# A change to a kernel

A Trainium2 kernel in raw Bass. Each change is traced through the code before it is run; then its result is given, and at the end why.

## The inputs

From the reference program:

~~~python
kernel_name = 'mk_adaln_ffn_d2_seqx_r4_0ea196'
~~~

The reference program's inputs, by name, type and shape:

~~~text
x: float32 [8, 512, 256]
itok_B_0_8: int32 [8]
itok_B_0_7: int32 [8]
L0_cond_W1: float32 [10, 256, 64]
L0_cond_b1: float32 [10, 64]
L0_cond_W2: float32 [10, 64, 256]
L0_cond_b2: float32 [10, 256]
L0_cond_gamma: float32 [10, 256]
L0_cond_beta: float32 [10, 256]
L0_ffn_W1: float32 [1024, 256]
L0_ffn_b1: float32 [1024]
L0_ffn_W2: float32 [256, 1024]
L0_ffn_b2: float32 [256]
L1_cond_weight: float32 [8, 256, 256]
L1_cond_bias: float32 [8, 256]
L1_ffn_w1: float32 [1024, 256]
L1_ffn_conv_w: float32 [1024, 1, 3]
L1_ffn_conv_b: float32 [1024]
L1_ffn_w2: float32 [256, 1024]
~~~

## The kernel

This version passes the check below. Parts that the changes do not touch are left out, as marked.

~~~python
from contextlib import ExitStack
import numpy as np
import concourse.bass as bass
from concourse import mybir
ALU = mybir.AluOpType
ACT = mybir.ActivationFunctionType
AX_X = mybir.AxisListType.X
F32 = mybir.dt.float32
F16 = mybir.dt.float16
BF16 = mybir.dt.bfloat16
I32 = mybir.dt.int32
U16 = mybir.dt.uint16
P = 128
OFFSET = 1536.0
ROUND = float(3 << 22) + 0x6600
QMAX = 127.0
INTEGER = float(3 << 22)
CODE = 128.0
UNIT = 2.0 ** -24
QEPS = 1e-5
LN_EPS = 1e-5
def build_program(nc, t):
    B, S, D = t["x"].shape
    H = t["w1a"].shape[1]
    A = t["cw1"].shape[2]
    L = t["cw1"].shape[0]
    NS = t["cwl1"].shape[0]
    KD = D // P
    KH = H // P
    TB = S // P
    PAIRS = B * TB // 2
    NW = float(H * D)
    assert TB == 4 and KD == 2 and KH == 8 and S == 512 and A == 64 and B % 2 == 0
    with ExitStack() as ctx:
        def sb(name, shape, dt=F32):
            return ctx.enter_context(nc.sbuf_tensor(name, shape, dt))
        def sem(name):
            return ctx.enter_context(nc.semaphore(name))
        def sems(name, n):
            return [sem(f"{name}{k}") for k in range(n)]
        def wait(eng, s, n):
            if isinstance(n, int) and n <= 0:
                return
            eng.wait_ge(s, n)
        psum = ctx.enter_context(nc.psum_tensor("banks", [P, 8, 512], F32))
        def bank(k, n=1):
            return psum[:, k, :] if n == 1 else psum[:, k:k + n, :]
        def bank16(k, dt):
            return psum[:, k, :].bitcast(dt)
        id32 = sb("id32", [P, P])
        id16 = sb("id16", [P, P], F16)
        idb = sb("idb", [P, P], BF16)
        ones = sb("ones", [P, P])
# ... lines 54 to 61 left out
        wsum = sb("wsum", [P, 4])
        tiny = sb("tiny", [P, 1])
        ws = sb("ws", [P, 4])
# ... lines 65 to 71 left out
        w_up0 = tern[0][:, :].rearrange("p (k h) -> p k h", k=KD)
        w_dn0 = tern[1][:, :].rearrange("p (k d) -> p k d", k=KH)
        w_up1 = tern[2][:, :].rearrange("p (k h) -> p k h", k=KD)
        w_dn1 = tern[3][:, :].rearrange("p (k d) -> p k d", k=KH)
        x2T = sb("x2T", [P, TB, KD, P])
        xT = [sb("xT", [P, KD, S]), x2T[:, :, :, :].rearrange("p a k c -> p (a k c)").rearrange("p (k s) -> p k s", k=KD)]
# ... lines 78 to 85 stand in the diff
        xx = [sb("xx", [P, 2, D]), dqb[0][:, :].rearrange("p (a d) -> p a d", a=2)]
        sums = [sb(f"sums{k}", [P, 2]) for k in range(2)]
        nmean = [sb(f"nmean{k}", [P, 2]) for k in range(2)]
        ssq = [sb(f"ssq{k}", [P, 2]) for k in range(2)]
        squares_out = [sb(f"squares{k}", [P, D], BF16)[:, :] for k in range(4)]
        vare = [sb(f"vare{k}", [P, 2]) for k in range(2)]
        rstd = [sb(f"rstd{k}", [P, 2]) for k in range(2)]
        zg = sb("zg", [P, 2, D])
# ... lines 94 to 108 left out
        r1 = [sb(f"r1_{k}", [P, H], U16) for k in range(TB)]
        q1T = [sb(f"q1T{k}", [P, KH, P], BF16) for k in range(TB)]
        b1row, b1rest = g1[1], g1[0]
# ... lines 112 to 119 stand in the diff
        s_ones = sem("s_ones")
        s_hone = sem("s_hone")
        s_raw = sems("s_raw", 4)
        s_wsum = sem("s_wsum")
        s_wtot = sem("s_wtot")
        s_wsc = sem("s_wsc")
        s_low = sem("s_low")
        s_tern = sems("s_tern", 4)
# ... lines 128 to 130 left out
        s_ldid = sem("s_ldid")
        s_ldb2 = sem("s_ldb2")
        s_ids = sem("s_ids")
        s_ldT = sems("s_ldT", 2)
# ... lines 135 to 141 stand in the diff
        s_xx = sem("s_xx")
        s_nmean = sems("s_nmean", PAIR)
        s_ssq = sem("s_ssq")
        s_vare = sem("s_vare")
        s_rstd = sem("s_rstd")
        s_zg = sem("s_zg")
        s_z = sem("s_z")
# ... lines 149 to 153 left out
        s_split = sems("s_split", 3)
        s_qc = sem("s_qc")
        s_zT = sem("s_zT")
        s_qT = sem("s_qT")
# ... lines 158 to 164 left out
        s_r1 = sems("s_r1", TB)
        s_q1T = sems("s_q1T", TB)
# ... lines 167 to 193 left out
        s2 = [sb(f"s2_{k}", [P, 1]) for k in range(2)]
        qs2 = [sb(f"qs2_{k}", [P, 1]) for k in range(2)]
        dq2 = [sb(f"dq2_{k}", [P, 1]) for k in range(TB)]
# ... lines 197 to 205 stand in the diff
        s_tabz = sem("s_tabz")
        s_ldtab = sem("s_ldtab")
        s_subj = sem("s_subj")
        s_table = sem("s_table")
        p_dq2 = sem("p_dq2")
        p_xT = sems("p_xT", 2)
        p_xTe = sems("p_xTe", 2)
        p_lin = sems("p_lin", 2)
        p_y = sems("p_y", 2)
# ... lines 215 to 218 left out
        p_ry = sems("p_ry", 2)
        p_yT = sem("p_yT")
        p_yTe = sem("p_yTe")
        p_bc = sem("p_bc")
        p_bce = sem("p_bce")
# ... lines 224 to 231 left out
        p_cT = sems("p_cT", TB)
        p_silu = sems("p_silu", TB)
        p_am2 = sem("p_am2")
        p_s2 = sem("p_s2")
        p_qs2 = sems("p_qs2", TB)
        p_r2 = sems("p_r2", TB)
        p_q2T = sems("p_q2T", TB)
        p_dn = sems("p_dn", TB)
        p_o = sems("p_o", TB)
        p_st = sems("p_st", 2)
        def item(ap, n):
            return ap[bass.ds(n, 1)].squeeze(0)
        def on(op, b, *k):
            if 0 <= b < B:
                op(b, *k)
        def later(op, b):
            if b > 0:
                on(op, b)
# ... lines 250 to 254 left out
        def pair(b, p):
            return PAIR * b + p + 1
# ... lines 257 to 267 left out
        xT_tiles = t["xT"].rearrange("(k p) (b s) -> b p k s", p=P, b=B)
# ... lines 269 to 273 left out
        def _(sp):
            sp.dma_start(ids_sb[:, 0:B], t["ids0"]).then_inc(s_ids, 16)
            def language(b):
                return sp.value_load(ids_sb[0:1, bass.ds(b, 1)], min_val=0, max_val=L - 1)
            def load_adapter_weights(b):
                par = b % 2
                wait(sp, s_hmm, b - 1)
                wait(sp, s_relu, b - 1)
                lang = language(b)
                sp.dma_start(cw1[par][:, :, :], item(cw1_all, lang)).then_inc(s_ldT[par], 16)
                sp.dma_start(cb1[par][:, :], item(t["cb1"], lang)).then_inc(s_ldcb[par], 16)
            def load_second(b):
                par = b % 2
                lang = language(b)
# ... lines 288 to 302 stand in the diff
                    .then_inc(s_raw[n], 16)
            def transpose1(b, j):
                sp.wait_ge(s_r1[j], b + 1)
                wait(sp, s_dn, tile(b - 1, j))
                sp.dma_start_transpose(q1T[j][:, :, :].bitcast(U16), r1[j][:, :]).then_inc(s_q1T[j], 16)
            def slot1(s):
                on(transpose1, s - 4, 0)
                later(load_adapter_weights, s)
# ... lines 311 to 317 stand in the diff
            def load2(b):
                par = b % 2
                if b == 0:
                    sp.wait_ge(s_ids, 32)
                subj = sp.value_load(ids_sb[0:1, bass.ds(b + B, 1)], min_val=0, max_val=NS - 1)
                wait(sp, p_lin[1], b - 1)
                sp.dma_start(wl1[par][:, :, :], item(wl_all, subj)).then_inc(p_ldw[par], 16)
            def transpose2(b, k):
                sp.wait_ge(p_r2[k], b + 1)
                if b == 0 and k < 2:
                    sp.wait_ge(s_dn, tile(B - 1, k))
                if k >= 2:
                    sp.wait_ge(p_dn[k - 2], b + 1)
                else:
                    wait(sp, p_dn[k + 2], b)
                sp.dma_start_transpose(q2T[k % 2][:, :, :], r2[k % 2][:, :]).then_inc(p_q2T[k], 16)
            def store2(b, k):
                sp.wait_ge(p_o[k], b + 1)
                sp.dma_start(out_tiles[b, k], tokens(b)[:, k, :]).then_inc(p_st[k % 2], 16)
# ... lines 337 to 346 left out
            def load_ids():
                sp.dma_start(ids_sb[:, B:2 * B], t["ids1"]).then_inc(s_ids, 16)
            def load_table():
                sp.wait_ge(s_tabz, 1)
                for r in (32, 64, 96):
                    sp.dma_start(table32[r:r + NS, :], t["bl1"]).then_inc(s_ldtab, 16)
            def load_taps():
                sp.dma_start(taps[:, :, :], t["taps"].rearrange("(k p) j -> p k j", p=P)).then_inc(s_const, 16)
                sp.dma_start(convb[:, :], t["convb"]).then_inc(s_const, 16)
            def load_first_rows():
                sp.dma_start(xT[0][:, :, :], xT_tiles[0]).then_inc(s_ldT[0], 16)
                sp.wait_ge(s_ids, 16)
# ... lines 359 to 370 stand in the diff
                transpose1(6, 1); transpose1(6, 2); transpose1(6, 3); load2(2); transpose1(7, 0)
                transpose1(7, 1); transpose1(7, 2); load2(3); transpose1(7, 3); transpose2(0, 0)
            run(opening, slot1, closing, slot2)
            sp.wait_ge(p_st[0], 32 * B)
            sp.wait_ge(p_st[1], 32 * B)
        @block.scalar
        def _(act):
            act.dma_start(raw[0].rearrange("p (k h) -> p k h", k=KD),
                          t["w1a"].rearrange("(k p) h -> p k h", p=P)).then_inc(s_raw[0], 16)
            act.dma_start(id32[:, :], t["ident"]).then_inc(s_ldid, 16)
# ... lines 381 to 385 left out
            act.dma_start(b2f[:, :], t["b2a"].to_broadcast([P, D])).then_inc(s_ldb2, 16)
            act.wait_ge(s_ones, 1)
            act.activation(tiny[:, :], ones[:, 0:1], ACT.Gelu)
            def scaled_weights(n):
                act.wait_ge(s_wsc, 2 * n + 2)
                act.activation(raw[n], raw[n], ACT.Copy, scale=iws[:, n:n + 1], bias=INTEGER).then_inc(s_wround, 1)
            def ternary(n):
                act.wait_ge(s_wclip, n)
                act.activation(tern[n][:, :], raw[n], ACT.Copy, bias=-INTEGER).then_inc(s_tern[n], 1)
            def identities():
                act.wait_ge(s_ldid, 16)
                act.activation(id16[:, :], id32[:, :], ACT.Copy)
                act.activation(idb[:, :], id32[:, :], ACT.Copy).then_inc(s_ident, 1)
            def weight_sum(n):
                act.wait_ge(s_raw[n], 16)
                wait(act, s_wsum, n)
                act.activation(junk, raw[n], ACT.Abs, accum_out=wsum[:, n:n + 1]).then_inc(s_wsum, 1)
            def bias_leading():
                act.wait_ge(s_wsc, 2)
                act.wait_ge(s_ldb1, 48)
                act.activation(bias9b[:, :], b1row[:, :], ACT.Copy, scale=iws[:, 0:1]).then_inc(s_b1, 1)
                act.wait_ge(s_b1, 1)
                act.activation(b1row[:, :], b1row[:, :], ACT.Copy, scale=iws[:, 0:1]).then_inc(s_b1, 1)
            def bias_middle():
                act.wait_ge(s_b1, 3)
                act.activation(bias9b[64:P, :], b1rest[64:P, :], ACT.Copy).then_inc(s_b1, 1)
            def load_rows(b):
                par = b % 2
                wait(act, s_hmm, b - 1)
                act.dma_start(xT[par][:, :, :], xT_tiles[b]).then_inc(s_ldT[par], 16)
            def load_tokens(b):
                par = b % 2
                wait(act, s_xx, pair(b - 2, 1))
                act.dma_start(tokens(b), x_tiles[b]).then_inc(s_ldx[par], 16)
            def adapter_hidden(b):
# ... lines 421 to 428 stand in the diff
                for k in range(2):
                    ins = act.activation(squares_out[2 * p + k], xx[p][:, k, :], ACT.Square, bias=nmean[p][:, k:k + 1],
                                         accum_out=ssq[p][:, k:k + 1])
                ins.then_inc(s_ssq, 1)
            def round_z(b, p):
                act.wait_ge(s_qsz, pair(b, p))
                wait(act, s_zT, pair(b, p - 1))
                for k in range(2):
                    ins = act.activation(rz[:, k, :], z[p][:, k, :], ACT.Copy, scale=qsz[p][:, k:k + 1], bias=ROUND)
                ins.then_inc(s_rz, 1)
            def untranspose_z(b, p):
# ... lines 440 to 443 left out
                act.activation(qcT[p][:, :, :].rearrange("p a c -> p (a c)"),
                               bank16(BANK_QT, BF16)[:, 512:768], ACT.Copy).then_inc(s_qT, 1)
# ... lines 446 to 452 left out
            def round1(b, j):
                act.wait_ge(s_qs1, tile(b, j))
                wait(act, s_q1T[j], 16 * b)
                act.activation(r1[j][:, :], g1[j % 2][:, :], ACT.Copy, scale=qs1[j % 2][:, 0:1],
                               bias=CODE).then_inc(s_r1[j], 1)
# ... lines 458 to 472 left out
            def lead(b, k):
                act.wait_ge(p_xT[k], b + 1)
                wait(act, p_lin[k], b)
                act.activation(x2T[:, 2 * k:2 * k + 2, :, :].rearrange("p a k c -> p (a k c)"),
                               bank(bank_x(b)), ACT.Copy).then_inc(p_xTe[k], 1)
            def evacuate(b, k):
                act.wait_ge(p_lin[k], b + 1)
                wait(act, p_ry[k], b)
                act.activation(y[:, 2 * k:2 * k + 2, :], bank(bank_y(b)).rearrange("p (a d) -> p a d", a=2),
                               ACT.Copy).then_inc(p_y[k], 1)
            def lead_q(b):
                act.wait_ge(p_yT, b + 1)
                wait(act, p_up, KH * (b - 1))
                act.activation(yT[b % 2][:, :, :], bank16(bank_y(b), F16).rearrange("p (k s) -> p k s", k=KD),
                               ACT.Copy, bias=-OFFSET).then_inc(p_yTe, 1)
            def lead_scales(b):
                act.wait_ge(p_bc, b + 1)
                if b == 0:
                    act.wait_ge(s_zg, PAIRS)
                    act.wait_ge(s_ssq, PAIRS)
                wait(act, p_a, KH * (b - 1))
                act.activation(dqb[b % 2][:, :], bank(bank_x(b)), ACT.Copy).then_inc(p_bce, 1)
# ... lines 495 to 502 left out
            def silu(b, k):
                act.wait_ge(p_cT[k], b + 1)
                if b == 0 and k < 2:
                    act.wait_ge(s_r1[k + 2], B)
                wait(act, p_r2[(k + 2) % TB], b + 1 if k >= 2 else b)
                act.activation(g2[k % 2][:, :], bank(BANK_C, 2), ACT.Silu).then_inc(p_silu[k], 1)
            def round2(b, k):
                act.wait_ge(p_qs2[k], b + 1)
                if b == 0 and k < 2:
                    act.wait_ge(s_q1T[k], 16 * B)
# ... lines 513 to 516 left out
                act.activation(r2[k % 2][:, :], g2[k % 2][:, :], ACT.Copy, scale=qs2[k % 2][:, 0:1],
                               bias=CODE).then_inc(p_r2[k], 1)
            def slot2(s):
# ... lines 520 to 536 left out
                on(last_tap, s - 1, 3)
                on(silu, s - 2, 0)
                on(last_tap, s - 1, 4)
# ... lines 540 to 546 stand in the diff
                gelu(0, 1); untranspose_z(0, 1); squares(2, 0); ternary(1); squares(2, 1); gelu(0, 2)
                round_z(1, 0); adapter_hidden(3); load_rows(4); gelu(0, 3); untranspose_z(1, 0); weight_sum(3)
                scaled_weights(2); round_z(1, 1); load_tokens(4); gelu(1, 0); gelu(1, 1); squares(3, 0)
                squares(3, 1); untranspose_z(1, 1); adapter_hidden(4); round_z(2, 0); scaled_weights(3)
                gelu(1, 2); gelu(1, 3); untranspose_z(2, 0); round_z(2, 1); load_rows(5); ternary(2)
                load_tokens(5); gelu(2, 0); gelu(2, 1); untranspose_z(2, 1); squares(4, 0); round_z(3, 0)
                gelu(2, 2); ternary(3)
# ... lines 554 to 558 left out
                lead(2, 0); last_tap(0, 6); last_tap(0, 7); last_tap(1, 0); evacuate(2, 0); lead(2, 1)
                last_tap(1, 1); last_tap(1, 2); last_tap(1, 3); evacuate(2, 1); last_tap(1, 4); silu(0, 0)
            run(opening, slot1, closing, slot2)
# ... lines 562 to 567 stand in the diff
            pool.memset(table32[:, :], 0.0).then_inc(s_tabz, 1)
            pool.memset(qc[:, :, :, :], 0.0)
            def clipped_weights(n):
# ... lines 571 to 575 left out
            def bias_table():
                pool.wait_ge(s_ldid, 16)
                pool.tensor_tensor(subjects[:, :], id32[:, 32:32 + NS], id32[:, 64:64 + NS], ALU.add).then_inc(s_subj, 1)
                pool.wait_ge(s_subj, 1)
                pool.tensor_tensor(subjects[:, :], subjects[:, :], id32[:, 96:96 + NS], ALU.add).then_inc(s_subj, 1)
# ... lines 581 to 589 left out
            def negative_mean(b, p):
                pool.wait_ge(s_xx, pair(b, p))
                wait(pool, s_ssq, pair(b - 1, p))
                wait(pool, s_zg, pair(b - 1, p))
                pool.tensor_scalar(nmean[p][:, :], sums[p][:, :], -1.0 / D, 0.0, ALU.mult, ALU.add) \
                    .then_inc(s_nmean[p], 1)
            def inverse_deviation(b, p):
                pool.wait_ge(s_ssq, pair(b, p))
                wait(pool, s_z, pair(b - 1, p))
# ... lines 599 to 602 left out
            def residual(b, p):
# ... lines 604 to 606 left out
                pool.wait_ge(s_xx, pair(b, p))
                pool.tensor_tensor(xs[:, n, :, :], xs[:, n, :, :],
                                   b2f[:, :].unsqueeze(1).to_broadcast([P, 2, D]), ALU.add).then_inc(s_xb, 1)
            def split_scales(b, p):
# ... lines 611 to 613 left out
                pool.tensor_copy(parts[0], qsz[p][:, :].unsqueeze(2).to_broadcast([P, 2, 3])).then_inc(s_split[0], 1)
# ... lines 615 to 617 left out
                pool.tensor_copy(parts[1], qsr1[:, :].unsqueeze(2).to_broadcast([P, 2, 3])).then_inc(s_split[2], 1)
                pool.wait_ge(s_split[2], pair(b, p))
                pool.tensor_tensor(parts[2], qsr1[:, :].unsqueeze(2).to_broadcast([P, 2, 3]),
                                   qc[:, :, 1:2, 1].to_broadcast([P, 2, 3]), ALU.subtract).then_inc(s_qc, 1)
            def scale_of_up1(b, p):
                if b == 0:
                    pool.wait_ge(s_wsc, 1)
                pool.wait_ge(s_sz, pair(b, p))
                wait(pool, s_gelu, tile(b - 1, 2 * p + 1))
                pool.tensor_scalar(dqz[p][:, :], sz[p], ws[:, 0:1], 0.0, ALU.mult, ALU.add).then_inc(s_dqz, 1)
# ... lines 628 to 632 left out
            def scale_of_down1(b, j):
                if b == 0:
                    pool.wait_ge(s_wsc, 3)
# ... lines 636 to 639 left out
            def column_sums(n):
# ... lines 641 to 643 left out
                pool.tensor_tensor(colpart[:, :, :], w[:, 0:4, :], w[:, 4:8, :], ALU.add).then_inc(s_colpart, 1)
# ... lines 645 to 648 left out
                pool.tensor_tensor(colsum[n][:, :], colpart[:, 0, :], colpart[:, 1, :], ALU.add).then_inc(s_colsum, 1)
            def round_y(b, k):
                wait(pool, p_yT, b)
                pool.wait_ge(p_qsy, b + 1)
                for j in (2 * k, 2 * k + 1):
                    ins = pool.tensor_scalar(ry[:, j, :], y[:, j, :], qsy[:, j:j + 1], ROUND, ALU.mult, ALU.add)
# ... lines 655 to 664 left out
            def middle_tap(b, f):
# ... lines 666 to 671 left out
                pool.tensor_scalar(mid[f // 2 % 2][:, f % 2, :], apad[:, f, 1:S + 1], taps[:, f, 1:2],
                                   convb[:, f:f + 1], ALU.mult, ALU.add).then_inc(p_mid, 1)
            def tap_sum(b, q):
# ... lines 675 to 677 left out
                pool.tensor_tensor(c[:, 2 * q:2 * q + 2, :], c[:, 2 * q:2 * q + 2, :],
                                   mid[q % 2][:, :, :], ALU.add).then_inc(p_sum, 1)
            def round2(b, k):
# ... lines 681 to 685 left out
                pool.tensor_scalar(r2[k % 2][:, :], g2[k % 2][:, :], qs2[k % 2][:, 0:1], CODE,
                                   ALU.mult, ALU.add).then_inc(p_r2[k], 1)
# ... lines 688 to 751 left out
                scale_of_down(0, 0); tap_sum(1, 1); middle_tap(1, 4); middle_tap(1, 5); middle_tap(1, 6)
                middle_tap(1, 7); tap_sum(1, 2); tap_sum(1, 3)
            run(opening, slot1, closing, slot2)
# ... lines 755 to 763 stand in the diff
                dve.tensor_scalar(nthr[:, n:n + 1], ws[:, n:n + 1], -0.5, None, ALU.mult)
                dve.reciprocal(iws[:, n:n + 1], ws[:, n:n + 1]).then_inc(s_wsc, 1)
            def ternary(n):
                dve.wait_ge(s_wsc, 2 * n + 2)
                dve.wait_ge(s_raw[n], 16)
                dve.tensor_scalar(lowb, raw[n], nthr[:, n:n + 1], None, ALU.is_lt).then_inc(s_low, 1)
                dve.wait_ge(s_low, n + 1)
                dve.scalar_tensor_tensor(out=tern[n][:, :], in0=raw[n], scalar=thr[:, n:n + 1],
                                         in1=lowb, op0=ALU.is_gt, op1=ALU.subtract).then_inc(s_tern[n], 1)
# ... lines 773 to 775 left out
            def add_adapted(b, p):
                dve.wait_ge(s_admm, pair(b, p))
                dve.wait_ge(s_ldx[b % 2], 16 * (b // 2 + 1))
                wait(dve, s_zg, pair(b - 1, p))
                wait(dve, s_ssq, pair(b - 1, p))
                for k in range(2):
                    ins = dve.scalar_tensor_tensor(out=xx[p][:, k, :], in0=bank(BANK_AD)[:, k * D:(k + 1) * D],
                                                   scalar=1.0, in1=xs[:, PAIR * b + p, k, :], op0=ALU.mult,
                                                   op1=ALU.add, accum_out=sums[p][:, k:k + 1])
# ... lines 785 to 795 stand in the diff
                dve.wait_ge(s_rstd, pair(b, p))
# ... lines 797 to 803 stand in the diff
                dve.tensor_reduce(amz[p], z[p][:, :, :], AX_X, ALU.max, apply_absolute_value=True) \
                    .then_inc(s_amz, 1)
            def scale_z(b, p):
                dve.wait_ge(s_amz, pair(b, p))
                wait(dve, s_dqz, pair(b - 1, p))
                dve.tensor_scalar(sz[p], amz[p], QEPS, 1.0 / QMAX, ALU.max, ALU.mult).then_inc(s_sz, 1)
# ... lines 810 to 827 left out
            def final1(b, j):
# ... lines 829 to 832 left out
                dve.scalar_tensor_tensor(out=xs[:, PAIR * b + p, k, :], in0=bank(BANK_DN)[:, k * D:(k + 1) * D],
                                         scalar=dq1[j][:, 0:1], in1=xs[:, PAIR * b + p, k, :],
                                         op0=ALU.mult, op1=ALU.add).then_inc(s_x1, 1)
# ... lines 836 to 843 left out
            def scale_y(b):
                wait(dve, p_dqy, b)
                dve.wait_ge(p_amy, b + 1)
                dve.tensor_scalar(sy, amy, QEPS, 1.0 / QMAX, ALU.max, ALU.mult).then_inc(p_sy, 1)
# ... lines 848 to 852 left out
            def dequant(b, f):
                dve.wait_ge(p_up, KH * b + f + 1)
                dve.wait_ge(p_bce, b + 1)
# ... lines 856 to 858 left out
            def first_tap(b, f):
# ... lines 860 to 862 left out
                dve.scalar_tensor_tensor(out=conv[b % 2][:, f, :], in0=apad[:, f, 0:S],
                                         scalar=taps[:, f, 0:1], in1=bank(BANK_U[(KH * b + f) % 3]),
                                         op0=ALU.mult, op1=ALU.add).then_inc(p_first, 1)
# ... lines 866 to 879 left out
            def final2(b, k):
                dve.wait_ge(p_dn[k], b + 1)
                dve.wait_ge(p_dq2, TB * b + k + 1)
                dve.scalar_tensor_tensor(out=tokens(b)[:, k, :], in0=bank(BANK_D2)[:, (k % 2) * D:(k % 2 + 1) * D],
                                         scalar=dq2[k][:, 0:1], in1=tokens(b)[:, k, :],
                                         op0=ALU.mult, op1=ALU.add).then_inc(p_o[k], 1)
# ... lines 886 to 914 left out
            def slot2(s):
# ... lines 916 to 945 left out
                on(first_tap, s, 0)
                on(first_tap, s, 1)
                on(absmax2, s - 2, 3)
# ... lines 949 to 955 stand in the diff
                absmax1(0, 0); inverse_z(1, 0); scale1(0, 0); absmax1(0, 1); inverse1(0, 0); add_adapted(2, 1)
                weight_scale(2); normalise(1, 1); scale1(0, 1); absmax_z(1, 1); inverse1(0, 1); centre(2, 0)
                scale_z(1, 1); absmax1(0, 2); normalise(2, 0); inverse_z(1, 1); absmax1(0, 3); scale1(0, 2)
                absmax_z(2, 0); add_adapted(3, 0); inverse1(0, 2); centre(2, 1); scale_z(2, 0); scale1(0, 3)
                add_adapted(3, 1); inverse1(0, 3); final1(0, 0); normalise(2, 1); inverse_z(2, 0); absmax1(1, 0)
                weight_scale(3); absmax1(1, 1); scale1(1, 0); final1(0, 1); inverse1(1, 0); absmax_z(2, 1)
                scale1(1, 1); centre(3, 0); final1(0, 2); inverse1(1, 1); scale_z(2, 1); normalise(3, 0)
# ... lines 963 to 984 left out
        @block.tensor
        def _(pe):
            pe.wait_ge(s_ones, 1)
# ... lines 988 to 1011 stand in the diff
                par = b % 2
                pe.wait_ge(s_relu, b + 1)
                pe.wait_ge(s_ldw2[par], 32 * (b // 2 + 1))
                wait(pe, s_xx, pair(b, p - 1))
                for k in range(2):
                    c = (2 * p + k) * P
                    ins = pe.matmul(bank(BANK_AD)[:, k * D:(k + 1) * D], hT[:, c:c + P], cw2[par][:, :],
                                    start=True, stop=True)
                ins.then_inc(s_admm, 1)
            def transpose_z(b, p):
                if b == 0:
                    pe.wait_ge(s_ident, 2)
                pe.wait_ge(s_rz, pair(b, p))
                pe.wait_ge(s_qc, pair(b, p))
                wait(pe, s_qT, pair(b, p - 1))
                r16 = rz[:, :, :].bitcast(F16)
                for k in range(2):
                    for c in range(KD):
                        pe.transpose(bank16(BANK_QT, F16)[:, (k * KD + c) * P:(k * KD + c + 1) * P],
                                     r16[:, k, 2 * c * P:2 * (c + 1) * P:2], id16[:, :])
                for k in range(2):
                    ins = pe.transpose(bank16(BANK_QT, BF16)[:, 512 + k * P:512 + (k + 1) * P],
                                       qc[:, k, :, :].rearrange("p i j -> p (i j)"), idb[:, :])
                ins.then_inc(s_zT, 1)
            def up1(b, j):
                p, k = j // 2, j % 2
                if b == 0:
                    pe.wait_ge(s_tern[0], 1)
                    pe.wait_ge(s_b1, 5)
                    pe.wait_ge(s_wsc, 4)
                pe.wait_ge(s_qT, pair(b, p))
                wait(pe, s_gelu, tile(b, j - 2))
                for m in range(2):
                    o = bank(BANK_UP + 2 * k + m)
                    for c in range(KD):
                        pe.matmul(o, qT[p][:, k, c, :], w_up0[:, c, m * 512:(m + 1) * 512], start=(c == 0), stop=False)
                    ins = pe.matmul(o, qcT[p][:, k, :], bias9b[:, m * 512:(m + 1) * 512], start=False, stop=True)
                ins.then_inc(s_up, 1)
            def down1(b, j):
                k = j % 2
                if b == 0:
                    pe.wait_ge(s_tern[1], 1)
                    pe.wait_ge(s_uncode, 1)
                    pe.wait_ge(s_colsum, 1)
                pe.wait_ge(s_q1T[j], 16 * (b + 1))
                wait(pe, s_x1, tile(b, j - 1))
                o = bank(BANK_DN)[:, k * D:(k + 1) * D]
                for c in range(KH):
                    pe.matmul(o, q1T[j][:, c, :].bitcast(F16), w_dn0[:, c, :], start=(c == 0), stop=False)
                ins = pe.matmul(o, uncode[:, :], colsum[1][:, :], start=False, stop=True)
                ins.then_inc(s_dn, 1)
            def slot1(s):
# ... lines 1064 to 1066 left out
                once(s, B, transpose_x, 0, 0)
                on(adapter_out, s, 0)
                on(down1, s - 4, 3)
                once(s, B, transpose_x, 0, 1)
                on(up1, s - 2, 0)
                on(down1, s - 3, 0)
# ... lines 1073 to 1078 stand in the diff
            def transpose_x(b, k):
# ... lines 1080 to 1089 stand in the diff
                    for j in range(KD):
                        c = (a * KD + j) * P
                        ins = pe.transpose(bank(bank_x(b))[:, c:c + P], tokens(b)[:, 2 * k + a, j * P:(j + 1) * P],
                                           id32[:, :])
                ins.then_inc(p_xT[k], 1)
            def linear(b, k):
                par = b % 2
                pe.wait_ge(p_xTe[k], b + 1)
# ... lines 1098 to 1106 stand in the diff
                if b == 0 and k == 0:
                    pe.wait_ge(s_ids, 32)
                    pe.wait_ge(s_subj, 2)
                    pe.wait_ge(s_table, 4)
                subj = pe.value_load(ids_sb[0:1, bass.ds(b + B, 1)], min_val=0, max_val=NS - 1)
                for a in range(2):
                    for j in range(KD):
                        pe.matmul(bank(bank_y(b))[:, a * D:(a + 1) * D], x2T[:, 2 * k + a, j, :],
                                        wl1[par][:, j, :], start=(j == 0), stop=False)
                    ins = pe.matmul(bank(bank_y(b))[:, a * D:(a + 1) * D],
                                    subjects[:, bass.ds(subj, 1)].to_broadcast([P, P]), table[:, :],
                                    start=False, stop=True)
                ins.then_inc(p_lin[k], 1)
            def transpose_y(b):
# ... lines 1121 to 1124 left out
                for k in range(TB):
                    for j in range(KD):
                        c = (j * TB + k) * P
                        ins = pe.transpose(bank16(bank_y(b), F16)[:, c:c + P],
                                           r16[:, k, 2 * j * P:2 * (j + 1) * P:2], id16[:, :])
                ins.then_inc(p_yT, 1)
            def spread_scales(b):
                pe.wait_ge(p_dqy, b + 1)
                pe.wait_ge(p_xTe[1], b + 1)
                for k in range(TB):
                    ins = pe.transpose(bank(bank_x(b))[:, k * P:(k + 1) * P],
                                       dqy[:, k:k + 1].to_broadcast([P, P]), id32[:, :])
                ins.then_inc(p_bc, 1)
            def up(b, f):
                if b == 0 and f == 0:
                    pe.wait_ge(s_gelu, tile(B - 1, TB - 2))
# ... lines 1141 to 1148 stand in the diff
                                    yT[b % 2][:, k, :], start=(k == 0), stop=(k == KD - 1))
                ins.then_inc(p_up, 1)
            def transpose_conv(b, k):
                if k == 0:
                    pe.wait_ge(p_sum, TB * b + TB)
                    if b == 0:
                        pe.wait_ge(s_gelu, tile(B - 1, TB - 1))
# ... lines 1156 to 1158 left out
                for f in range(KH):
                    ins = pe.transpose(bank(BANK_C + f // KT)[:, (f % KT) * P:(f % KT + 1) * P],
                                       conv[b % 2][:, f, k * P:(k + 1) * P], id32[:, :])
                ins.then_inc(p_cT[k], 1)
            def down2(b, k):
                if b == 0 and k == 0:
                    pe.wait_ge(s_x1, tile(B - 1, TB - 1))
# ... lines 1166 to 1174 left out
                ins = pe.matmul(o, uncode[:, :], colsum[3][:, :], start=False, stop=True)
                ins.then_inc(p_dn[k], 1)
            def slot2(s):
# ... lines 1178 to 1194 left out
                on(down2, s - 3, 2)
                on(transpose_conv, s - 2, 2)
                on(spread_scales, s)
# ... lines 1198 to 1210 stand in the diff
                up1(7, 1); transpose_z(7, 1); spread_scales(0); down1(6, 1); transpose_y(0); up1(7, 2)
                up1(7, 3); transpose_x(1, 0); up(0, 0); up(0, 1); up(0, 2); transpose_x(1, 1); linear(1, 0)
                down1(6, 2); linear(1, 1); up(0, 3); up(0, 4); up(0, 5); down1(6, 3); spread_scales(1)
                down1(7, 0); transpose_y(1); up(0, 6); transpose_x(2, 0); up(0, 7); up(1, 0); linear(2, 0)
                transpose_x(2, 1); up(1, 1); up(1, 2); up(1, 3); down1(7, 1); linear(2, 1); up(1, 4)
                transpose_conv(0, 0); up(1, 5); up(1, 6); transpose_conv(0, 1); down1(7, 2); spread_scales(2)
                up(1, 7); transpose_conv(0, 2); down1(7, 3); transpose_y(2)
            run(opening, slot1, closing, slot2)
def kernel(x, itok_B_0_8, itok_B_0_7, L0_cond_W1, L0_cond_b1, L0_cond_W2, L0_cond_b2, L0_cond_gamma,
# ... lines 1220 to 1226 left out
    B, S, D = x.shape
# ... lines 1228 to 1258 left out
~~~

## The check

Each version is built for the chip and then run in the instruction-level simulator with its race detector on. The run must end, and the outputs must be finite and agree with the reference within bounds. A version can fail by a data race, a semaphore race, a deadlock, NaN or inf, wrong values, a read of memory that it has not written, or a refusal by the build. The simulator fills memory that was never written with NaN and refuses most reads of bytes that still belong to an earlier tile. The race detector takes semaphore waits and drains, with what follows from them, as order. Queue order serves between TensorE's matmuls and transposes, except in the row-tile case below; on another engine it does not order a compute instruction's write after an earlier compute instruction's read, whatever the distance. It also counts as data races, when nothing orders them, two engines on one PSUM bank and 32-partition quadrant, reads included; two matmuls from different row tiles of one tiling mode into one bank and quadrant; and two Pool instructions in which different Q7 cores both read or both write the same 16 partitions, the cores being counted from each operand's start partition. A wait on an engine's compute instruction covers its earlier compute instructions. Most reads of SBUF or PSUM bytes last written under another tensor's name are refused, padding included.

## Change 1, to the kernel above

~~~diff
--- before.py
+++ after.py
@@ -78,8 +78,11 @@
         cw1 = [sb(f"cw1_{k}", [P, KD, A]) for k in range(2)]
         cb1 = [sb(f"cb1_{k}", [A, 1]) for k in range(2)]
         cw2 = [sb(f"cw2_{k}", [A + 1, D]) for k in range(2)]
-        gam = [sb(f"gam{k}", [P, D]) for k in range(2)]
-        bet = [sb(f"bet{k}", [P, D]) for k in range(2)]
+        affine = sb("affine", [L, 2, D])
+        affineT = sb("affineT", [P, 2 * KD, B])
+        row_of = sb("row_of", [L, 1])
+        langs = sb("langs", [L, B], I32)
+        chosen = sb("chosen", [L, B])
         dqb = [sb(f"dqb{k}", [P, S]) for k in range(2)]
         mid_all = [sb(f"mid{k}", [P, 2 * S + 1]) for k in range(2)]
         hT = sb("hT", [A + 1, S])
@@ -112,8 +115,11 @@
         xs = sb("xs", [P, PAIRS, 2, D])
         lowb = mid_all[0][:, 0:H].bitcast(BF16)
         junk = mid_all[1][:, 0:H].bitcast(BF16)
-        BANK_AD, BANK_DN, BANK_QT, BANK_UP, BANK_IN = 0, 1, 2, 3, 7
-        BANK_TOTAL = [BANK_UP + 3, BANK_UP + 3, BANK_IN, BANK_IN]
+        BANK_AD, BANK_DN, BANK_QT, BANK_UP, BANK_GB = 0, 1, 2, 3, 7
+        totals = bank(BANK_QT)[:, 384:388]
+        columns = bank(BANK_GB)[:, 0:2 * KD * B].rearrange("p (c b) -> p c b", b=B)
+        gam = bank(BANK_GB)[:, 0:D]
+        bet = bank(BANK_GB)[:, D:2 * D]
         PAIR = TB // 2
         s_const = sem("s_const")
         s_ident = sem("s_ident")
@@ -135,7 +141,13 @@
         s_ldcb = sems("s_ldcb", 2)
         s_ldw2 = sems("s_ldw2", 2)
         s_ldx = sems("s_ldx", 2)
-        s_ldgb = sems("s_ldgb", 2)
+        s_ldgb = sem("s_ldgb")
+        s_langs = sem("s_langs")
+        s_rowof = sem("s_rowof")
+        s_chosen = sem("s_chosen")
+        s_gbc = sem("s_gbc")
+        s_gbT = sem("s_gbT")
+        s_gb = sem("s_gb")
         s_hmm = sem("s_hmm")
         s_relu = sem("s_relu")
         s_admm = sem("s_admm")
@@ -197,9 +209,9 @@
         mid = [mid_all[k][:, 1:2 * S + 1].rearrange("p (r s) -> p r s", r=2) for k in range(2)]
         BANK_C, BANK_D2 = 5, 1
         def bank_x(b):
-            return BANK_IN if b == 0 else 0
+            return 0
         def bank_y(b):
-            return BANK_AD if b == 0 else 2
+            return BANK_GB if b == 0 else 2
         BANK_U = [3, 4, 7]
         KT = KH // 2
         p_ldw = sems("p_ldw", 2)
@@ -288,15 +300,11 @@
                 wait(sp, s_admm, pair(b - 2, 1))
                 sp.dma_start(cw2[par][0:A, :], item(t["cw2"], lang)).then_inc(s_ldw2[par], 16)
                 sp.dma_start(cw2[par][A:A + 1, :], t["cb2"][bass.ds(lang, 1), :]).then_inc(s_ldw2[par], 16)
-            def load_norm(b):
-                par = b % 2
-                lang = language(b)
-                wait(sp, s_zg, pair(b - 2, 1))
-                wait(sp, s_z, pair(b - 2, 1))
-                sp.dma_start(gam[par][:, :], t["gamma"][bass.ds(lang, 1), :].to_broadcast([P, D])) \
-                    .then_inc(s_ldgb[par], 16)
-                sp.dma_start(bet[par][:, :], t["beta"][bass.ds(lang, 1), :].to_broadcast([P, D])) \
-                    .then_inc(s_ldgb[par], 16)
+            def load_langs():
+                sp.dma_start(langs[:, :], t["ids0"].to_broadcast([L, B])).then_inc(s_langs, 16)
+            def load_affine():
+                sp.dma_start(affine[:, 0, :], t["gamma"]).then_inc(s_ldgb, 16)
+                sp.dma_start(affine[:, 1, :], t["beta"]).then_inc(s_ldgb, 16)
             def load_weights(n):
                 sp.dma_start(raw[n].rearrange("p (k h) -> p k h", k=[KD, KH][n % 2]),
                              t[["w1a", "w2a", "w1b", "w2b"][n]].rearrange("(k p) h -> p k h", p=P)) \
@@ -311,7 +319,6 @@
                 on(transpose1, s - 4, 1)
                 later(load_second, s)
                 on(transpose1, s - 4, 2)
-                later(load_norm, s - 1)
                 once(s, B, load2, 0)
                 on(transpose1, s - 4, 3)
                 once(s, B, load2, 1)
@@ -359,12 +366,13 @@
             def load_first_tokens():
                 sp.dma_start(tokens(0), x_tiles[0]).then_inc(s_ldx[0], 16)
             load_first_rows()
+            load_langs()
             def opening():
-                load_adapter_weights(0); load_second(0); load_first_tokens(); load_norm(0)
+                load_adapter_weights(0); load_second(0); load_first_tokens(); load_affine()
                 load_adapter_weights(1); load_weights(1); load_second(1); load_weights(2)
-                load_adapter_weights(2); load_norm(1); load_taps(); load_second(2); load_second(3)
-                load_adapter_weights(3); load_norm(2); load_weights(3); load_adapter_weights(4); load_second(4)
-                load_table(); transpose1(0, 0); transpose1(0, 1); transpose1(0, 2); load_norm(3); load_ids()
+                load_adapter_weights(2); load_taps(); load_second(2); load_second(3)
+                load_adapter_weights(3); load_weights(3); load_adapter_weights(4); load_second(4)
+                load_table(); transpose1(0, 0); transpose1(0, 1); transpose1(0, 2); load_ids()
                 transpose1(0, 3)
             def closing():
                 transpose1(5, 0); transpose1(5, 1); transpose1(5, 2); transpose1(5, 3); transpose1(6, 0)
@@ -421,8 +429,11 @@
                 act.wait_ge(s_hmm, b + 1)
                 act.wait_ge(s_ldcb[b % 2], 16 * (b // 2 + 1))
                 wait(act, s_admm, pair(b - 1, 1))
-                act.activation(hT[0:A, :], bank(BANK_IN)[0:A, :], ACT.Relu, bias=cb1[b % 2][:, 0:1]) \
+                act.activation(hT[0:A, :], bank(BANK_AD)[0:A, :], ACT.Relu, bias=cb1[b % 2][:, 0:1]) \
                     .then_inc(s_relu, 1)
+            def affine_columns():
+                act.wait_ge(s_gbc, 1)
+                act.activation(affineT[:, :, :], columns, ACT.Copy).then_inc(s_gbT, 1)
             def squares(b, p):
                 act.wait_ge(s_nmean[p], b + 1)
                 wait(act, s_rstd, pair(b - 1, p))
@@ -540,7 +551,7 @@
                 on(evacuate, s, 1)
                 on(round2, s - 3, 3)
             def opening():
-                weight_sum(0); load_rows(1); bias_leading(); adapter_hidden(0); load_tokens(1); bias_middle()
+                weight_sum(0); load_rows(1); bias_leading(); adapter_hidden(0); load_tokens(1); affine_columns(); bias_middle()
                 identities(); load_rows(2); squares(0, 0); load_tokens(2); squares(0, 1); adapter_hidden(1)
                 weight_sum(1); load_rows(3); round_z(0, 0); weight_sum(2); untranspose_z(0, 0); squares(1, 0)
                 squares(1, 1); adapter_hidden(2); scaled_weights(1); round_z(0, 1); gelu(0, 0); load_tokens(3)
@@ -562,6 +573,8 @@
         @block.gpsimd
         def _(pool):
             pool.memset(ones[:, :], 1.0).then_inc(s_ones, 1)
+            pool.iota(row_of[:, :], pattern=[[0, 1]], base=0, channel_multiplier=1,
+                      allow_small_or_imprecise_dtypes=True).then_inc(s_rowof, 1)
             pool.memset(nhalf[:, :], -0.5).then_inc(s_ident, 1)
             pool.memset(uncode[:, :], -CODE * UNIT).then_inc(s_uncode, 1)
             pool.memset(b1row[:, :], 0.0).then_inc(s_b1z, 1)
@@ -755,9 +768,13 @@
         @block.vector
         def _(dve):
             dve.memset(hT[A:A + 1, :], 1.0).then_inc(s_hone, 1)
+            def choose_languages():
+                dve.wait_ge(s_langs, 16)
+                dve.wait_ge(s_rowof, 1)
+                dve.tensor_scalar(chosen[:, :], langs[:, :], row_of[:, 0:1], None, ALU.is_equal).then_inc(s_chosen, 1)
             def weight_scale(n):
                 dve.wait_ge(s_wtot, n + 1)
-                dve.tensor_scalar(ws[:, n:n + 1], psum[:, BANK_TOTAL[n], n:n + 1], 1.0 / NW, QEPS, ALU.mult, ALU.max) \
+                dve.tensor_scalar(ws[:, n:n + 1], totals[:, n:n + 1], 1.0 / NW, QEPS, ALU.mult, ALU.max) \
                     .then_inc(s_wsc, 1)
                 dve.wait_ge(s_wsc, 2 * n + 1)
                 dve.tensor_scalar(thr[:, n:n + 1], ws[:, n:n + 1], 0.5, None, ALU.mult)
@@ -785,11 +802,11 @@
                 ins.then_inc(s_xx, 1)
             def centre(b, p):
                 dve.wait_ge(s_nmean[p], b + 1)
-                dve.wait_ge(s_ldgb[b % 2], 32 * (b // 2 + 1))
+                dve.wait_ge(s_gb, b + 1)
                 wait(dve, s_z, pair(b, p - 1))
                 for k in range(2):
                     ins = dve.scalar_tensor_tensor(out=zg[:, k, :], in0=xx[p][:, k, :], scalar=nmean[p][:, k:k + 1],
-                                                   in1=gam[b % 2][:, :], op0=ALU.add, op1=ALU.mult)
+                                                   in1=gam, op0=ALU.add, op1=ALU.mult)
                 ins.then_inc(s_zg, 1)
             def normalise(b, p):
                 dve.wait_ge(s_zg, pair(b, p))
@@ -797,7 +814,7 @@
                 wait(dve, s_rz, pair(b - 1, p))
                 for k in range(2):
                     ins = dve.scalar_tensor_tensor(out=z[p][:, k, :], in0=zg[:, k, :], scalar=rstd[p][:, k:k + 1],
-                                                   in1=bet[b % 2][:, :], op0=ALU.mult, op1=ALU.add)
+                                                   in1=bet, op0=ALU.mult, op1=ALU.add)
                 ins.then_inc(s_z, 1)
             def absmax_z(b, p):
                 dve.wait_ge(s_z, pair(b, p))
@@ -949,7 +966,7 @@
                 on(final2, s - 2, 0)
                 on(dequant, s, 3)
             def opening():
-                weight_scale(0); ternary(0); add_adapted(0, 0); centre(0, 0); add_adapted(0, 1); normalise(0, 0)
+                choose_languages(); weight_scale(0); ternary(0); add_adapted(0, 0); centre(0, 0); add_adapted(0, 1); normalise(0, 0)
                 absmax_z(0, 0); scale_z(0, 0); inverse_z(0, 0); centre(0, 1); add_adapted(1, 0); normalise(0, 1)
                 weight_scale(1); add_adapted(1, 1); absmax_z(0, 1); bias_last(); scale_z(0, 1); centre(1, 0)
                 normalise(1, 0); inverse_z(0, 1); centre(1, 1); absmax_z(1, 0); add_adapted(2, 0); scale_z(1, 0)
@@ -988,24 +1005,32 @@
             pe.wait_ge(s_hone, 1)
             for _ in range(14):
                 pe.matmul(bank(BANK_UP + 3)[:, 0:P], ones[:, :], ones[:, :], start=True, stop=True)
-            batches, totals = [], []
             def weight_total(n):
                 pe.wait_ge(s_wsum, n + 1)
-                wait(pe, s_wsc, 2 * n - 1)
-                if n >= 2:
-                    wait(pe, s_relu, len(batches))
-                    totals.append(n)
-                pe.matmul(psum[:, BANK_TOTAL[n], n:n + 1], ones[:, :], wsum[:, n:n + 1], start=True, stop=True) \
+                pe.matmul(totals[:, n:n + 1], ones[:, :], wsum[:, n:n + 1], start=True, stop=True) \
                     .then_inc(s_wtot, 1)
+            def affine_columns():
+                pe.wait_ge(s_ldgb, 32)
+                pe.wait_ge(s_chosen, 1)
+                for c in range(2 * KD):
+                    ins = pe.matmul(columns[:, c, :], affine[:, c // KD, (c % KD) * P:(c % KD + 1) * P], chosen[:, :],
+                                    start=True, stop=True)
+                ins.then_inc(s_gbc, 1)
+            def affine_rows(b):
+                if b == 0:
+                    pe.wait_ge(s_gbT, 1)
+                    pe.wait_ge(s_ldid, 16)
+                wait(pe, s_z, pair(b - 1, 1))
+                for c in range(2 * KD):
+                    ins = pe.transpose(bank(BANK_GB)[:, c * P:(c + 1) * P],
+                                       affineT[:, c, b:b + 1].to_broadcast([P, P]), id32[:, :])
+                ins.then_inc(s_gb, 1)
             def adapter_in(b):
                 par = b % 2
                 pe.wait_ge(s_ldT[par], 32 * (b // 2 + 1))
-                wait(pe, s_relu, b)
-                if totals:
-                    pe.wait_ge(s_wsc, 2 * totals[-1] + 1)
-                batches.append(b)
+                wait(pe, s_xx, pair(b - 1, 1))
                 for k in range(KD):
-                    ins = pe.matmul(bank(BANK_IN)[0:A, :], cw1[par][:, k, :], xT[par][:, k, :],
+                    ins = pe.matmul(bank(BANK_AD)[0:A, :], cw1[par][:, k, :], xT[par][:, k, :],
                                     start=(k == 0), stop=(k == KD - 1))
                 ins.then_inc(s_hmm, 1)
             def adapter_out(b, p):
@@ -1073,6 +1098,7 @@
                 on(transpose_z, s - 2, 1)
                 on(adapter_out, s, 1)
                 on(up1, s - 2, 1)
+                on(affine_rows, s)
                 on(down1, s - 3, 1)
                 on(up1, s - 2, 2)
                 on(down1, s - 3, 2)
@@ -1080,10 +1106,9 @@
                 pe.wait_ge(s_x1, tile(b, 2 * k + 1))
                 if k == 0:
                     if b == 0:
-                        pe.wait_ge(s_relu, B)
+                        pe.wait_ge(s_xx, PAIRS)
                     else:
                         pe.wait_ge(p_bce, b)
-                        pe.wait_ge(p_yTe, 1)
                 else:
                     pe.wait_ge(p_xTe[0], b + 1)
                 for a in range(2):
@@ -1098,9 +1123,10 @@
                 pe.wait_ge(p_ldw[par], 16 * (b // 2 + 1))
                 if k == 0:
                     if b == 0:
-                        pe.wait_ge(s_xx, PAIRS)
+                        pe.wait_ge(s_z, PAIRS)
+                    elif b == 1:
+                        pe.wait_ge(s_qT, PAIRS)
                     else:
-                        pe.wait_ge(s_qT, PAIRS)
                         pe.wait_ge(p_yTe, b)
                 else:
                     pe.wait_ge(p_y[0], b + 1)
@@ -1141,8 +1167,6 @@
                     pe.wait_ge(s_tern[2], 1)
                 pe.wait_ge(p_yTe, b + 1)
                 g = KH * b + f
-                if g == 2:
-                    pe.wait_ge(p_bce, 1)
                 wait(pe, p_first, g - 2)
                 for k in range(KD):
                     ins = pe.matmul(bank(BANK_U[g % 3]), w_up1[:, k, f * P:(f + 1) * P],
@@ -1198,13 +1222,13 @@
                 on(transpose_y, s)
                 on(down2, s - 3, 3)
             def opening():
-                weight_total(0); adapter_in(0); adapter_out(0, 0); adapter_out(0, 1); adapter_in(1)
-                adapter_out(1, 0); weight_total(1); adapter_out(1, 1); transpose_z(0, 0); adapter_in(2)
-                up1(0, 0); adapter_out(2, 0); up1(0, 1); transpose_z(0, 1); adapter_out(2, 1); weight_total(2)
+                weight_total(0); adapter_in(0); affine_columns(); adapter_out(0, 0); affine_rows(0); adapter_out(0, 1); adapter_in(1)
+                adapter_out(1, 0); weight_total(1); adapter_out(1, 1); affine_rows(1); transpose_z(0, 0); adapter_in(2)
+                up1(0, 0); adapter_out(2, 0); up1(0, 1); transpose_z(0, 1); adapter_out(2, 1); affine_rows(2); weight_total(2)
                 up1(0, 2); adapter_in(3); up1(0, 3); transpose_z(1, 0); adapter_out(3, 0); up1(1, 0)
-                adapter_out(3, 1); down1(0, 0); up1(1, 1); down1(0, 1); weight_total(3); transpose_z(1, 1)
+                adapter_out(3, 1); affine_rows(3); down1(0, 0); up1(1, 1); down1(0, 1); weight_total(3); transpose_z(1, 1)
                 adapter_in(4); down1(0, 2); up1(1, 2); adapter_out(4, 0); up1(1, 3); transpose_z(2, 0)
-                down1(0, 3); adapter_out(4, 1); up1(2, 0); up1(2, 1); transpose_z(2, 1); down1(1, 0)
+                down1(0, 3); adapter_out(4, 1); affine_rows(4); up1(2, 0); up1(2, 1); transpose_z(2, 1); down1(1, 0)
                 down1(1, 1); up1(2, 2); down1(1, 2)
             def closing():
                 linear(0, 0); transpose_z(7, 0); down1(5, 3); up1(6, 3); linear(0, 1); down1(6, 0); up1(7, 0)
~~~

### Trace

1. Hunks in order.
- SBUF: `gam`/`bet` (four [128,256] tiles) go; `affine`, `affineT`, `row_of`, `langs`, `chosen` arrive.
- Banks: `BANK_IN` goes; `BANK_GB`=7; `totals` is bank 2 columns 384:388; `columns`, `gam`, `bet` lie in bank 7.
- Semaphores: `s_ldgb` becomes single; `s_langs`, `s_rowof`, `s_chosen`, `s_gbc`, `s_gbT`, `s_gb` are new.
- `bank_x` is always 0; `bank_y(0)` is 7.
- SP: `load_norm` goes; `load_langs` and `load_affine` come.
- ACT: relu reads bank 0; `affine_columns` is new.
- Pool: an `iota` fills `row_of`.
- DVE: `choose_languages`; `weight_scale` reads `totals`; `centre` and `normalise` read PSUM and wait on `s_gb`.
- PE: `weight_total` loses its `s_wsc` and `s_relu` waits; `affine_columns` and `affine_rows` are new; `adapter_in` moves to bank 0; the `transpose_x`, `linear` and `up` waits change; the opening and slot orders gain the new calls.

2. Are the new operands written and legal? `row_of` is written by `iota` with `s_rowof`; `langs` by a DMA with `s_langs`; `choose_languages` waits 16 and 1. `affine` gets two DMAs, and PE waits `s_ldgb` 32, the full sum. `chosen` has `s_chosen`. The column matmul contracts over L partitions of `affine` (L by 128) and `chosen` (L by B), giving [128,B]. `centre` takes SBUF `xx` and PSUM `gam`: one PSUM tensor input, which the Trainium skill's PSUM page allows. `normalise` likewise reads SBUF `zg` and PSUM `bet`. Space shrinks. These close.

3. Columns to rows. PE fills `columns` in bank 7, `s_gbc`=1; ACT copies to `affineT`, `s_gbT`=1; `affine_rows(0)` waits 1 before overwriting bank 7. PE opening has `affine_columns()` before `adapter_out(0, 0)`. ACT has `adapter_hidden(0); load_tokens(1); affine_columns()`, and of PE's work `adapter_hidden(0)` needs only `adapter_in(0)`. No cycle for b=0.

4. `affine_rows(b)` has `wait(pe, s_z, pair(b - 1, 1))`, which is 2(b-1)+2 = 2b. `s_z` rises once per `normalise`, so `affine_rows(b)` needs the first 2b normalises. PE is one in-order stream here, and so is DVE, each held by its own waits. Do the two opening orders agree? Take b=1: need 2, that is `normalise(0, 1)`. DVE before it: `weight_scale(0) ... add_adapted(1, 0); normalise(0, 1)`. `add_adapted(1, 0)` needs `adapter_out(1, 0)`, which PE has before `affine_rows(1)`. `centre(0, 1)` needs `s_gb`>=1, from `affine_rows(0)`. Closed for b=1.

5. Take b=2: need `s_z`>=4, so `normalise(1, 1)`. The DVE opening after `normalise(0, 1)` is `weight_scale(1); add_adapted(1, 1); ... normalise(1, 0); ... add_adapted(2, 0); scale_z(1, 0)`, and the next printed line goes on `absmax1(0, 0); ... add_adapted(2, 1)`, then `weight_scale(2); normalise(1, 1)`. The hunk's seven lines start at 949, so the line with `absmax1(0, 0)` is 956: nothing lies between. `normalise(1, 1)` thus comes after `weight_scale(2)`, whose first line is `dve.wait_ge(s_wtot, n + 1)`, a wait for 3.

6. Who gives `s_wtot`=3? Only `weight_total(2)` on PE. The changed PE opening reads `adapter_out(2, 1); affine_rows(2); weight_total(2)`. So PE stands at `s_z`>=4 before it issues `weight_total(2)`. The normalises ahead of `weight_scale(2)` on DVE are (0,0), (0,1), (1,0): `s_z`=3. PE waits for 4, DVE waits for `s_wtot` 3 while it stands at 2. Each waits on the other.

7. Could anything break this? `s_z` has one printed incrementer, the end of `normalise`; `s_wtot` has one, in `weight_total`. Both openings are fixed Python call lists with no branch, and the blocks are raw, so nothing reorders them. `wait` skips only counts at or below 0; 4 is not skipped. Can DVE even reach `weight_scale(2)`? `absmax1(0, 0)` and `absmax1(0, 1)` hang on work of `up1(0, 0)` and `up1(0, 1)`, which PE has before `affine_rows(2)`; `add_adapted(2, 1)` needs `adapter_out(2, 1)`, also before. Even if DVE stuck earlier, `s_z` would still not reach 4. The cycle holds on every schedule.

8. Before the change PE had no wait on `s_z` at this place; `gam` and `bet` came by DMA, and SP carried the wait. Moving it onto PE made the order matter. The same happens again for b=3: `affine_rows(3)` needs `normalise(2, 1)`, which DVE has after `final1(0, 0)`, while PE has `down1(0, 0)` after `affine_rows(3)`. The waits of `final1` are left out, but it reads `bank(BANK_DN)`, which `down1` fills.

9. Is bank 2 shared safely? The transposes use F16 0:512 (fp32 columns 0:256) and BF16 512:768 (columns 256:384), so `totals` at 384:388 has its own bytes. The bank and quadrants are shared, though. `weight_total(2)` waits only `s_wsum` 3, and `weight_sum(2)` precedes `untranspose_z(0, 0)` on ACT; nothing printed holds it behind `untranspose_z(0, 1)`'s read of bank 2. PE never gets there in this run.

10. Earlier, though: `weight_scale(1)` on DVE reads `totals` while `transpose_z(0, 0)` on PE writes bank 2. PE has `affine_rows(1)`, which implies `normalise(0, 1)`, the call just before `weight_scale(1)`; the `s_wsc` 4 wait stands only in `up1(0, 0)`, after the transpose. `transpose_z(0, 0)` needs `round_z(0, 0)` and `s_qc`, whose DVE source, `inverse_z(0, 0)`, also precedes. So the printed lines leave that pair without order, on a bank both engines touch: a PSUM conflict under the check, unless left-out Pool lines of the `s_qc` chain order it.

11. Other removed waits. `wait(pe, s_wsc, 2 * n - 1)` for n=1: `adapter_out(0, 0)` follows relu 0, ACT has `bias_leading` (waits `s_wsc` 2) earlier, so it stays ordered. `adapter_in(b)` on bank 0 waits `s_xx` for the previous batch's second pair, which covers DVE's reads of bank 0; relu's read precedes `adapter_out`. `linear(0, 0)` waits `s_z` PAIRS before writing bank 7, covering `bet`'s last read. `up` on bank 7 waits `p_yTe`, after bank 7's evacuation. These hold.

12. Weighing. The cycle of steps 5 and 6 is complete in printed lines and is met on every schedule. The bank 2 sharing of step 10 is a real second fault that lies earlier in the run, but part of its chain is left out. The forecast is that PE halts at `affine_rows(2)` for `s_z` 4 while DVE halts at `weight_scale(2)` for `s_wtot` 3, and the run does not end; a bank race report is the main alternative.

Verdict before the run: it deadlocks (chance of passing: 2 in 100).

### Result

The version failed with a data race.

~~~text
PsumBankConflict: PSUM bank conflict (core 0): PE WRITE(banks) and the earlier DVE READ(banks) both use PSUM bank 2, partitions 0-31, and nothing orders them: the earlier instruction is DVE instruction #26 and engine PE is only synchronized with DVE instructions through #25.
Prior Instruction I-2774 : DVE TensorScalarPtr wait:S[s_wtot]>=2 out=[dt.float32@ws_set+1:[[4, 128], [1, 1]]] in=[dt.float32@banks_set+1409:[[4096, 128], [1, 1]], 0.000003814697265625, 0.00001] op0=AluOpType.mult reverse0=False op1=AluOpType.max reverse1=False apply_transpose=False is_tensor_scalar_addr=False is_scalar_tensor_tensor=False is_tensor_tensor_scan=False negate_second_output=False  update:S[s_wsc]++1
Current Instruction I-4499 :  PE Matmult wait:S[s_qc]>=1 out=[dt.float16@banks_set+2048:[[8192, 128], [1, 128]]] in=[dt.float16@id16_set:[[128, 128], [1, 128]], dt.float16@rz_set:[[1024, 128], [2, 128]]] start_tensor_calc=True stop_tensor_calc=True is_transpose=True tile_size=(128, 128) tile_position=(0, 0) 
~~~

## Trying a fix

Step 10 found it: DVE #26 is `weight_scale(1)` reading `totals`, and the PE write is `transpose_z(0, 0)`, both in bank 2. Waits must order every total against transposes and ACT's reads; the `affine_rows` cycles of steps 5, 6 and 8, still behind it, need reordering.

~~~diff
--- before.py
+++ after.py
@@ -1008,4 +1008,6 @@
             def weight_total(n):
                 pe.wait_ge(s_wsum, n + 1)
+                if n >= 2:
+                    pe.wait_ge(s_qT, n)
                 pe.matmul(totals[:, n:n + 1], ones[:, :], wsum[:, n:n + 1], start=True, stop=True) \
                     .then_inc(s_wtot, 1)
@@ -1047,4 +1049,8 @@
                 if b == 0:
                     pe.wait_ge(s_ident, 2)
+                if b == 0:
+                    pe.wait_ge(s_wsc, 3)
+                elif b == 1:
+                    pe.wait_ge(s_wsc, 5 + 2 * p)
                 pe.wait_ge(s_rz, pair(b, p))
                 pe.wait_ge(s_qc, pair(b, p))
@@ -1225,9 +1231,9 @@
                 weight_total(0); adapter_in(0); affine_columns(); adapter_out(0, 0); affine_rows(0); adapter_out(0, 1); adapter_in(1)
                 adapter_out(1, 0); weight_total(1); adapter_out(1, 1); affine_rows(1); transpose_z(0, 0); adapter_in(2)
-                up1(0, 0); adapter_out(2, 0); up1(0, 1); transpose_z(0, 1); adapter_out(2, 1); affine_rows(2); weight_total(2)
+                up1(0, 0); adapter_out(2, 0); up1(0, 1); transpose_z(0, 1); adapter_out(2, 1); weight_total(2); affine_rows(2)
                 up1(0, 2); adapter_in(3); up1(0, 3); transpose_z(1, 0); adapter_out(3, 0); up1(1, 0)
-                adapter_out(3, 1); affine_rows(3); down1(0, 0); up1(1, 1); down1(0, 1); weight_total(3); transpose_z(1, 1)
+                adapter_out(3, 1); down1(0, 0); up1(1, 1); down1(0, 1); weight_total(3); affine_rows(3); transpose_z(1, 1)
                 adapter_in(4); down1(0, 2); up1(1, 2); adapter_out(4, 0); up1(1, 3); transpose_z(2, 0)
-                down1(0, 3); adapter_out(4, 1); affine_rows(4); up1(2, 0); up1(2, 1); transpose_z(2, 1); down1(1, 0)
+                down1(0, 3); adapter_out(4, 1); up1(2, 0); up1(2, 1); transpose_z(2, 1); down1(1, 0); affine_rows(4)
                 down1(1, 1); up1(2, 2); down1(1, 2)
             def closing():
~~~

`s_wsc` 3, 5 and 7 put the reads of totals 1 to 3 before the next transpose; `s_qT` 2 and 3 put ACT's reads before totals 2 and 3. `affine_rows(2)` and `affine_rows(3)` now follow the PE work their normalises need. The place of `affine_rows(4)`, and of later calls in the slots, rests on left-out DVE and Pool orders, so a deadlock there is the main risk. Chance of passing: 62 in 100.

The patched version deadlocked.

~~~text
DeadlockException: Deadlock detected!
simulate(): machine quiescent with 18 timeline(s) still parked — deadlock:
  Core 0: DVE waits for PE, PE waits for DVE.
  Core 0: DVE is stuck at I-3125 (EventSemaphore, just before kernel.py:850): s_dn (Sem174) is 9 and must be >= 10. PE I-4897 (Matmult, kernel.py:1092) would add 1, but comes 13 instructions after I-4883, where PE is stuck; 22 more instructions would add to it.
  Core 0: PE is stuck a
~~~

### A second try, on top of the first

The bank race is gone; a deadlock that it hid, one that the first patch left in the slots, now shows. DVE waits for `s_dn` 10: `tile(2, 1)`, so likely `final1(2, 1)`. PE is parked 13 instructions earlier; the message is cut there. `down1(2, 1)` has nine matmuls, `affine_rows` four transposes, and `slot1` puts `affine_rows(s)` just before `down1(s - 3, 1)`, so PE likely stands in `affine_rows(5)`, waiting for `s_z` 10, the increment of `normalise(4, 1)`, which DVE has behind that final. A repair can issue `down1(s - 3, 1)` first. The end of the slot serves: `down1(s - 3, 2)` needs only that same final's `s_x1` and an earlier rounding, so it can go ahead too.

~~~diff
--- before.py
+++ after.py
@@ -1105,8 +1105,8 @@
                 on(adapter_out, s, 1)
                 on(up1, s - 2, 1)
-                on(affine_rows, s)
                 on(down1, s - 3, 1)
                 on(up1, s - 2, 2)
                 on(down1, s - 3, 2)
+                on(affine_rows, s)
             def transpose_x(b, k):
                 pe.wait_ge(s_x1, tile(b, 2 * k + 1))
~~~

PE now issues `down1(2, 1)`, `up1(3, 2)` and `down1(2, 2)` before it waits for `s_z` 10, so the final that DVE stands at can finish and `normalise(4, 1)` can follow. The same order serves batches 6 and 7. What remains is the left-out DVE slot order, and `linear(0, 0)`, which waits for `s_z` 16 at the matching point of the closing list. No bank or count changes. Chance of passing: 70 in 100.

The patched version passed the check.

The run confirms the order in the check, not on a chip. The patch cures the fault; `normalise(4, 1)` behind that final, and the rounding for `down1(2, 2)` ahead of that normalise, rest on left-out lines. PE gives up running `transpose_z(0, 0)` and `transpose_z(1, 1)` ahead of DVE's reads. `s_wsc` 5 adds nothing: `affine_rows(2)` already waits for `normalise(1, 1)`, which DVE has after `weight_scale(2)`. `s_qT` 3 adds nothing: ACT has `untranspose_z(1, 0); weight_sum(3)`. Totals 0 and 1 could instead return to `BANK_UP + 3`, where `up1(0, 0)` waits `s_wsc` 4.

## Why change 1 failed

By the check, two engines on one PSUM bank and quadrant need an order even where their bytes differ. The Trainium skill's PSUM page agrees: a chip does not arbitrate, and overlapping accesses raise `PSUM_COLLISION` and can return wrong data. Whether these two would overlap was not run.

Before the change `BANK_TOTAL` kept the totals out of bank 2, and `s_wsc` waits in `weight_total`, `up1(0, 0)` and `adapter_in` stood before the next PE writers.

The second fault follows another rule: a wait put on an in-order engine must not stand before work that its producer needs. SP's waits for `gam` and `bet` named `pair(b - 2, 1)`, since each had two buffers. Bank 7 holds one copy, so PE's wait names `pair(b - 1, 1)`, one batch nearer, and it stands before matmuls that DVE needs.

The trace in hindsight. Step 12 went wrong. Step 10 had the exact pair, yet step 12 set the deadlock first because it was "met on every schedule". In PE's list `transpose_z(0, 0)` stands before `affine_rows(2)`, and `weight_scale(1)` before `weight_scale(2)` on DVE, so the race is met before either engine halts. The race does not depend on the schedule either: the detector looks for an ordering, not an overlap. Step 10's escape through the `s_qc` chain was thin, since its DVE source `inverse_z(0, 0)` precedes `weight_scale(1)`.

The cycle of steps 5 to 7 recounts correctly (4 needed, 3 available), but no run met it: the race came first, and the first try reordered those calls. Step 8 lays the cycle to the move onto PE alone; the wait also came one batch nearer, and with `pair(b - 2, 1)` `affine_rows(2)` would need only 2. Steps 4 to 8 followed the opening lists only. The first try's deadlock likely shows the same kind of cycle in `slot1`, where the hunk put `on(affine_rows, s)` before `on(down1, s - 3, 1)`. The patched version moves `affine_rows` in the opening and in the slot.

The bank 2 pair suspected in step 9 needed its own order, which the patched version gives by waiting for `s_qT` 2 in `weight_total(2)`. A small slip in step 1: only `centre` waits on `s_gb`; `normalise` follows it through its `s_zg` wait, and nothing turns on this.

To carry over. When a small PSUM result is moved into free columns of a bank that another engine's work uses, check each access to it, reads and writes alike, against the other engines' accesses to that bank and quadrant, whatever the columns. With two faults found, place both in the engines' issue order: a race met before the hang is reported first. When a wait moves onto an in-order engine, check its place in the slot lists as well as in the opening.
